# A change to a kernel

A Trainium2 kernel in Tile for eight cores. Each change is traced through the code before it is run; then its result is given, and at the end why.

## The inputs

From the reference program:

~~~python
kernel_name = 'mk_sandwich_d1_jaxref_r4_72d827'
_drawn_inputs = setup_float32
def setup_float32(seed: int=0):
    np.random.seed(seed)
    _w = jnp.asarray
    def _L0_attn_setup():
        import jax, jax.numpy as jnp
        import numpy as np
        D_MODEL = 256
        NUM_HEADS = 16
        D_H = D_MODEL // NUM_HEADS
        BATCH, SEQ = (4, 512)
        key = jax.random.key(0)
        kx, kq, kk, kv, ko = jax.random.split(key, 5)
        sigma = (2.0 / (D_MODEL + D_MODEL)) ** 0.5
        def trunc(k):
            return jax.random.truncated_normal(k, -3.0, 3.0, (D_MODEL, D_MODEL), dtype=jnp.float32) * sigma
        return {'x': jax.random.normal(kx, (BATCH, SEQ, D_MODEL), dtype=jnp.float32), 'Wq': trunc(kq), 'Wk': trunc(kk), 'Wv': trunc(kv), 'Wo': trunc(ko)}
    _L0_attn_in = _L0_attn_setup()
    def _L0_ffn_setup():
        import jax, jax.numpy as jnp
        import numpy as np
        ALPHA = 1.702
        LIMIT = 7.0
        TOP_K = 2
        key = jax.random.key(0)
        ks = jax.random.split(key, 4)
        B, S, H, E, I = (2, 256, 256, 8, 512)
        return {'hidden_states': jax.random.normal(ks[0], (B, S, H), jnp.float32), 'router_weight': jax.random.normal(ks[1], (E, H), jnp.float32), 'router_bias': jnp.zeros((E,), jnp.float32), 'gate_up_proj': jax.random.normal(ks[2], (E, H, 2 * I), jnp.float32) * 0.02, 'gate_up_bias': jnp.zeros((E, 2 * I), jnp.float32), 'down_proj': jax.random.normal(ks[3], (E, I, H), jnp.float32) * 0.02, 'down_bias': jnp.zeros((E, H), jnp.float32)}
    _L0_ffn_in = _L0_ffn_setup()
    _d = {'L0_attn_x': _L0_attn_in['x'], 'L0_attn_Wq': _L0_attn_in['Wq'], 'L0_attn_Wk': _L0_attn_in['Wk'], 'L0_attn_Wv': _L0_attn_in['Wv'], 'L0_attn_Wo': _L0_attn_in['Wo'], 'L0_ffn_router_weight': _L0_ffn_in['router_weight'], 'L0_ffn_router_bias': _L0_ffn_in['router_bias'], 'L0_ffn_gate_up_proj': _L0_ffn_in['gate_up_proj'], 'L0_ffn_gate_up_bias': _L0_ffn_in['gate_up_bias'], 'L0_ffn_down_proj': _L0_ffn_in['down_proj'], 'L0_ffn_down_bias': _L0_ffn_in['down_bias']}
    _x0 = _d['L0_attn_x']
    _d['L0_attn_x'] = jax.random.normal(jax.random.fold_in(jax.random.key(0), 1), (8, 1024, 256), dtype=_x0.dtype)
    del _x0
    return _d
def setup_float32(seed=0):
    import zlib
    import numpy as np
    out = dict(_drawn_inputs(seed))
    spreads = {'L0_ffn_router_bias': (0.0, 0.486),
     'L0_ffn_gate_up_bias': (0.0, 0.1),
     'L0_ffn_down_bias': (0.0, 0.1)}
    factors = {}
    for name, (base, spread) in spreads.items():
        noise = np.random.default_rng([zlib.crc32(name.encode()), seed]).standard_normal(out[name].shape)
        drawn = base * np.exp(spread * noise) if base else spread * noise
        out[name] = jnp.asarray(drawn.astype(out[name].dtype))
    for name, factor in factors.items():
        out[name] = (out[name] * factor).astype(out[name].dtype)
    return out
def setup_inputs():
    return {k: jnp.asarray(v).astype(jnp.bfloat16) for k, v in setup_float32(0).items()}
~~~

## The kernel

This version passes the check below.

~~~python
import concourse.bass as bass
import concourse.tile as tile
from concourse import mybir
from contextlib import ExitStack
BF = mybir.dt.bfloat16
F32 = mybir.dt.float32
U32 = mybir.dt.uint32
I32 = mybir.dt.int32
ALU = mybir.AluOpType
AF = mybir.ActivationFunctionType
PSUM = bass.MemoryType.PSUM
ET = mybir.EngineType
AXX = mybir.AxisListType.X
EPS = 1e-5
GLU2_MAX = 13.999906
G = 128
def input_shard_spec():
    return {"L0_attn_x": (("core_a", "core_b", "hbm"), None, None)}
def kernel(tc, ins, outs):
    nc = tc.nc
    x_in = ins["L0_attn_x"]
    out = outs[0]
    V_, S_, P_, T_ = nc.vector, nc.scalar, nc.gpsimd, nc.tensor
    with ExitStack() as st:
        cp = st.enter_context(tc.tile_pool(name="const", bufs=1))
        wk = st.enter_context(tc.tile_pool(name="work", bufs=2))
        ps = st.enter_context(tc.tile_pool(name="ps", bufs=1, space=PSUM))
        def psum(tag, bufs, dt=F32, n=512):
            n = n if dt == F32 else 2 * n
            return ps.tile([128, n], dt, name=tag, tag=tag, bufs=bufs)
        sc_tile = lambda dt=F32: psum("sc", 2, dt, 1024)
        at_tile = lambda dt=F32: psum("at", 1, dt)
        gu_tile = lambda dt=F32: psum("gu", 2, dt)
        o_tile = lambda: psum("o", 1)
        x_sb = cp.tile([128, 8, 256], BF, name="x_sb")
        wraw = {}
        xt_tile = lambda: wk.tile([128, 16, 256], BF, name="xt", tag="xt", bufs=1)
        wr = xt_tile()
        for i, nm in enumerate(("Wq", "Wk", "Wv", "Wo")):
            wraw[nm] = wr[:, 2 * i:2 * i + 2, :]
        def wload(eng, nm):
            eng.dma_start(out=wraw[nm], in_=ins["L0_attn_" + nm][:, :].rearrange("(a p) i -> p a i", p=128))
        def xload(eng, t, n):
            eng.dma_start(out=x_sb[:, t:t + n, :], in_=x_in[0, 128 * t:128 * (t + n), :].rearrange("(t p) f -> p t f", p=128))
        xload(nc.sync, 0, 2)
        xload(S_, 2, 2)
        wload(nc.sync, "Wq")
        wload(S_, "Wk")
        wload(nc.sync, "Wv")
        wload(S_, "Wo")
        xload(nc.sync, 4, 4)
        ones = cp.tile([128, 128], BF, name="ones")
        V_.memset(ones[:], 1.0)
        ident = cp.tile([128, 128], BF, name="ident")
        P_.affine_select(out=ident[:], in_=ones[:], pattern=[[1, 128]], compare_op=ALU.is_equal,
                         fill=0.0, base=0, channel_multiplier=-1)
        nhalf = cp.tile([128, 8], F32, name="nhalf")
        V_.memset(nhalf[:], -0.5)
        groups = [(0, 4), (4, 3)]
        xsd, ysd = [], []
        for gi, (t0, T) in enumerate(groups):
            NT = 2 * T + 7
            xsd.append(nc.dram_tensor(f"xs{gi}", [NT * G, 256], BF))
            ysd.append(nc.dram_tensor(f"ys{gi}", [NT * G, 256], BF))
        rw = cp.tile([128, 256], BF, name="rw")
        rb = cp.tile([128, 8], BF, name="rb")
        db = cp.tile([128, 256], BF, name="db")
        row0 = cp.tile([128, 128], BF, name="row0")
        upper = cp.tile([128, 128], BF, name="upper")
        iota8 = cp.tile([128, 8], F32, name="iota8")
        iota16 = cp.tile([128, 16], F32, name="iota16")
        eG = cp.tile([128, 8], F32, name="eG")
        thr = cp.tile([128, 8], F32, name="thr")
        iotap = cp.tile([128, 1], F32, name="iotap")
        is127 = cp.tile([128, 1], F32, name="is127")
        ones8 = cp.tile([128, 8], F32, name="ones8")
        eoh = cp.tile([128, 8], BF, name="eoh")
        zer = cp.tile([128, 256], BF, name="zer")
        Wg = cp.tile([128, 8, 2, 1024], BF, name="Wg")
        Wd = cp.tile([128, 8, 4, 256], BF, name="Wd")
        def late_loads():
            P_.memset(rw[:], 0.0)
            nc.sync.dma_start(out=rw[0:8, :], in_=ins["L0_ffn_router_weight"][:, :])
            P_.memset(rb[:], 0.0)
            nc.sync.dma_start(out=rb[0:1, :], in_=ins["L0_ffn_router_bias"][:].rearrange("(a e) -> a e", a=1))
            P_.memset(db[:], 0.0)
            nc.sync.dma_start(out=db[0:8, :], in_=ins["L0_ffn_down_bias"][:, :])
            V_.tensor_scalar(out=db[0:8, :], in0=db[0:8, :], scalar1=2.0, scalar2=None, op0=ALU.mult)
            P_.memset(zer[:], 0.0)
            gup = ins["L0_ffn_gate_up_proj"]
            for e in range(8):
                nc.sync.dma_start(out=Wg[:, e, :, :], in_=gup[e, :, :].rearrange("(k p) n -> p k n", p=128))
            for e in range(0, 8, 2):
                nc.sync.dma_start(out=Wd[:, e:e + 2, :, :], in_=ins["L0_ffn_down_proj"][e:e + 2, :, :].rearrange("e (k p) n -> p e k n", p=128))
            for gi, (t0, T) in enumerate(groups):
                NT = 2 * T + 7
                nc.sync.dma_start(out=xsd[gi][:, :].rearrange("(n p) f -> p n f", p=128), in_=zer[:].unsqueeze(1).to_broadcast([128, NT, 256]))
        def late_consts():
            P_.affine_select(out=row0[:], in_=ones[:], pattern=[[0, 128]], compare_op=ALU.is_equal,
                             fill=0.0, base=0, channel_multiplier=1)
            P_.affine_select(out=upper[:], in_=ones[:], pattern=[[1, 128]], compare_op=ALU.is_gt,
                             fill=0.0, base=0, channel_multiplier=-1)
            P_.iota(iota8[:], pattern=[[1, 8]], base=0, channel_multiplier=0, allow_small_or_imprecise_dtypes=True)
            P_.iota(iota16[:], pattern=[[1, 16]], base=0, channel_multiplier=0, allow_small_or_imprecise_dtypes=True)
            P_.iota(eG[:], pattern=[[G, 8]], base=0, channel_multiplier=0, allow_small_or_imprecise_dtypes=True)
            P_.iota(thr[:], pattern=[[G, 8]], base=G, channel_multiplier=0, allow_small_or_imprecise_dtypes=True)
            P_.iota(iotap[:], pattern=[[0, 1]], base=0, channel_multiplier=1, allow_small_or_imprecise_dtypes=True)
            P_.memset(ones8[:], 1.0)
            V_.tensor_scalar(out=is127[:], in0=iotap[:], scalar1=127.0, scalar2=None, op0=ALU.is_equal)
            V_.tensor_scalar(out=eoh[:], in0=iota8[:], scalar1=iotap[:], scalar2=None, op0=ALU.is_equal)
        def fold_bias():
            gup = ins["L0_ffn_gate_up_proj"]
            for q in range(2):
                bc = xt_tile()[:].rearrange("p (e a) f -> p e (a f)", e=4)
                nc.sync.dma_start(out=bc, in_=gup[4 * q:4 * q + 4, 255:256, :].rearrange("e o n -> o e n").to_broadcast([128, 4, 1024]))
                for e in range(4):
                    V_.tensor_tensor(out=Wg[:, 4 * q + e, :, :], in0=Wg[:, 4 * q + e, :, :], in1=bc[:, e, :].unsqueeze(1).to_broadcast([128, 2, 1024]), op=ALU.subtract)
                    yield
            nc.sync.dma_start(out=Wg[127:128, :, 1, :], in_=ins["L0_ffn_gate_up_bias"][:, :].rearrange("(o e) n -> o e n", o=1))
            V_.tensor_scalar(out=Wg[96:128, :, 1, 512:1024], in0=Wg[96:128, :, 1, 512:1024], scalar1=is127[96:128, :], scalar2=None, op0=ALU.add)
            yield
        def rstd_of(o, var, T):
            ve = wk.tile([128, T], F32, name="ve", tag=f"ve{T}")
            P_.tensor_scalar(out=ve[:], in0=var, scalar1=EPS, scalar2=None, op0=ALU.add)
            P_.tensor_tensor(out=o, in0=ve[:], in1=nhalf[:, 0:T], op=ALU.pow)
        def stats(src, mv_slice):
            s6 = wk.tile([128, 6], F32, name="s6", tag="s6", bufs=4)
            V_.bn_stats(out=s6[:], in_=src)
            V_.bn_aggr(out=mv_slice, in_=s6[:])
        mv = cp.tile([128, 8, 2], F32, name="mv1")
        rs1 = cp.tile([128, 8], F32, name="rs1")
        xn = cp.tile([128, 8, 256], BF, name="xn")
        xnT = cp.tile([128, 2, 1024], BF, name="xnT")
        WT = {}
        for nm in ("Wq", "Wk"):
            WT[nm] = cp.tile([128, 2, 16, 32], BF, name="T" + nm)
            V_.memset(WT[nm][:], 0.0)
        for nm in ("Wv", "Wo"):
            WT[nm] = cp.tile([128, 2, 256], BF, name="T" + nm)
        QT = [cp.tile([128, 1024], BF, name=f"QT{g}") for g in range(4)]
        KT = [cp.tile([128, 1024], BF, name=f"KT{g}") for g in range(4)]
        V = cp.tile([128, 8, 16, 32], BF, name="V")
        def ln1(t0, n):
            for t in range(t0, t0 + n):
                stats(x_sb[:, t, :], mv[:, t, :])
            rstd_of(rs1[:, t0:t0 + n], mv[:, t0:t0 + n, 1], n)
            for t in range(t0, t0 + n):
                V_.tensor_scalar(out=xn[:, t, :], in0=x_sb[:, t, :], scalar1=mv[:, t, 0:1], scalar2=rs1[:, t:t + 1],
                                 op0=ALU.subtract, op1=ALU.mult)
        def wtrans(nm):
            p = gu_tile(BF)
            for a in range(2):
                for k in range(2):
                    c = (k * 2 + a) * 128
                    T_.transpose(p[:, c:c + 128], wraw[nm][:, a, 128 * k:128 * k + 128], ident[:])
            if nm in ("Wq", "Wk"):
                V_.tensor_copy(out=WT[nm][:, :, :, 0:16], in_=p[:, 0:512].rearrange("p (k h d) -> p k h d", k=2, h=16))
            elif nm == "Wv":
                S_.copy(WT[nm][:], p[:, 0:512].rearrange("p (k o) -> p k o", k=2))
            else:
                mo = wk.tile([128, 2], F32, name="mo", tag="mo", bufs=1)
                pv = p[:, 0:512].rearrange("p (k o) -> p k o", k=2)
                V_.reduce_sum(out=mo[:], in_=pv, axis=AXX)
                V_.tensor_scalar(out=mo[:], in0=mo[:], scalar1=1.0 / 256, scalar2=None, op0=ALU.mult)
                for k in range(2):
                    V_.tensor_scalar(out=WT[nm][:, k, :], in0=pv[:, k, :], scalar1=mo[:, k:k + 1], scalar2=None, op0=ALU.subtract)
        def xtrans(hf):
            p = sc_tile(BF)
            for k in range(2):
                for t in range(4):
                    c = k * 1024 + 128 * t
                    T_.transpose(p[:, c:c + 128], xn[:, 4 * hf + t, 128 * k:128 * k + 128], ident[:])
            V_.tensor_copy(out=xnT[:, :, 512 * hf:512 * hf + 512], in_=p[:].rearrange("p (k q) -> p k q", k=2)[:, :, 0:512])
        def proj(hf, g):
            q = slice(512 * hf, 512 * hf + 512)
            for nm, dst in (("Wq", QT), ("Wk", KT)):
                p = gu_tile()
                for k in range(2):
                    T_.matmul(p[:], lhsT=WT[nm][:, k, 4 * g:4 * g + 4, :].rearrange("p a b -> p (a b)"), rhs=xnT[:, k, q], start=k == 0, stop=k == 1)
                if nm == "Wq" or hf == 1:
                    V_.tensor_copy(out=dst[g][:, q], in_=p[:])
                else:
                    S_.copy(dst[g][:, q], p[:])
        def vproj(t):
            p = at_tile()
            for u in range(2):
                for k in range(2):
                    T_.matmul(p[:, 256 * u:256 * u + 256], lhsT=xnT[:, k, 128 * (t + u):128 * (t + u) + 128], rhs=WT["Wv"][:, k, :],
                              start=k == 0, stop=k == 1)
            V_.tensor_copy(out=V[:, t:t + 2, :, 0:16], in_=p[:].rearrange("p (u h d) -> p u h d", u=2, h=16))
        ln1(0, 2)
        ln1(2, 2)
        wtrans("Wq")
        wtrans("Wk")
        xtrans(0)
        proj(0, 0)
        wtrans("Wv")
        P_.memset(V[:, 0:4, :, :], 0.0)
        P_.memset(V[:, 0:4, :, 16:17], 1.0)
        vproj(0)
        vproj(2)
        late_loads()
        for g in range(1, 4):
            proj(0, g)
        rwT = cp.tile([128, 2, 8], BF, name="rwT")
        x1 = cp.tile([128, 8, 256], F32, name="x1")
        h = cp.tile([128, 8, 256], BF, name="h")
        hT = cp.tile([128, 2, 1024], BF, name="hT")
        oTs = {q0: cp.tile([128, 4, n], BF, name=f"oT{q0}") for q0, n in ((0, 512), (512, 384), (896, 128))}
        def attn(q0, nq):
            w = 512 if nq > 256 else nq
            nkp = 512 // w
            oT = oTs[q0]
            nkb = (q0 + nq) // 128
            lag = []
            def pv(g, op, P, kbs, kb0):
                for kb in kbs:
                    lo = max(0, 128 * kb - q0)
                    for j in range(4):
                        T_.matmul(op[32 * j:32 * j + 32, lo:nq], lhsT=V[:, kb, 4 * g + j, :], rhs=P[:, j, kb - kb0, lo:nq],
                                  start=kb == 0, stop=kb == nkb - 1, tile_position=(0, 32 * j))
                if kbs[-1] == nkb - 1:
                    V_.tensor_copy(out=oT[:, g, :], in_=op[:, 0:nq])
            for g in range(4):
                op = o_tile()
                for kb0 in range(0, nkb, nkp):
                    kbs = list(range(kb0, min(nkb, kb0 + nkp)))
                    Pf = wk.tile([128, 2048], BF, name="P", tag="P", bufs=3)
                    P = Pf[:, 0:nkp * 4 * nq].rearrange("p (a k q) -> p a k q", k=nkp, a=4)
                    lo = max(0, 128 * kb0 - q0)
                    for h0 in (0, 2):
                        s = sc_tile()
                        sv = s[:].rearrange("p (a k q) -> p a k q", k=nkp, a=2)
                        for kb in kbs:
                            for j in (h0, h0 + 1):
                                T_.matmul(sv[:, j - h0, kb - kb0, lo:nq], lhsT=KT[g][32 * j:32 * j + 32, 128 * kb:128 * kb + 128],
                                          rhs=QT[g][32 * j:32 * j + 32, q0 + lo:q0 + nq], start=True, stop=True, tile_position=(32 * j, 0))
                        S_.activation(P[:, h0:h0 + 2, 0:len(kbs), lo:nq], sv[:, :, 0:len(kbs), lo:nq], AF.Exp, scale=0.25)
                        if h0 == 0:
                            yield
                    for kb in kbs:
                        lo = max(0, 128 * kb - q0)
                        if 128 * kb >= q0:
                            P_.affine_select(out=P[:, :, kb - kb0, lo:lo + 128], in_=P[:, :, kb - kb0, lo:lo + 128],
                                             pattern=[[0, 4], [1, 128]], compare_op=ALU.is_ge, fill=0.0, base=0, channel_multiplier=-1)
                    lag.append((g, op, P, kbs, kb0))
                    if len(lag) > 1:
                        pv(*lag.pop(0))
                    yield
            while lag:
                pv(*lag.pop(0))
            yield
        def post(q0, nq):
            T = nq // 128
            oT = oTs[q0]
            for ta in range(0, T, 2):
                n = min(2, T - ta)
                tt = q0 // 128 + ta
                pt = gu_tile if ta else at_tile
                p = pt(BF)
                for u in range(n):
                    for g in range(4):
                        T_.transpose(p[:, 512 * u + 128 * g:512 * u + 128 * g + 128], oT[:, g, 128 * (ta + u):128 * (ta + u) + 128], ident[:])
                pv = p[:, 0:512 * n].rearrange("p (h d) -> p h d", d=32)
                rc = wk.tile([128, 16 * n], F32, name="rc", tag=f"rc{n}")
                V_.reciprocal(out=rc[:], in_=pv[:, :, 16])
                on = wk.tile([128, 16 * n, 16], BF, name="on", tag=f"on{n}")
                V_.tensor_tensor(out=on[:], in0=pv[:, :, 0:16], in1=rc[:].unsqueeze(2).to_broadcast([128, 16 * n, 16]), op=ALU.mult)
                yield
                p2 = pt(BF)
                for u in range(n):
                    for k in range(2):
                        T_.transpose(p2[:, 256 * u + 128 * k:256 * u + 128 * k + 128], on[:, 16 * u + 8 * k:16 * u + 8 * k + 8, :].rearrange("p a b -> p (a b)"), ident[:])
                onT = wk.tile([128, 256 * n], BF, name="onT", tag=f"onT{n}")
                V_.tensor_copy(out=onT[:], in_=p2[:, 0:256 * n])
                yield
                p3 = pt()
                mv2 = wk.tile([128, n, 2], F32, name="mv2", tag=f"mv2_{n}")
                for u in range(n):
                    for k in range(2):
                        T_.matmul(p3[:, 256 * u:256 * u + 256], lhsT=onT[:, 256 * u + 128 * k:256 * u + 128 * k + 128], rhs=WT["Wo"][:, k, :], start=k == 0, stop=k == 1)
                for u in range(n):
                    stats(p3[:, 256 * u:256 * u + 256], mv2[:, u, :])
                r = wk.tile([128, n], F32, name="r1", tag=f"r1{n}")
                rstd_of(r[:], mv2[:, :, 1], n)
                mv3 = wk.tile([128, n, 2], F32, name="mv3", tag=f"mv3_{n}")
                for u in range(n):
                    V_.scalar_tensor_tensor(out=x1[:, tt + u, :], in0=p3[:, 256 * u:256 * u + 256], scalar=r[:, u:u + 1], in1=x_sb[:, tt + u, :],
                                            op0=ALU.mult, op1=ALU.add)
                    stats(x1[:, tt + u, :], mv3[:, u, :])
                r2 = wk.tile([128, n], F32, name="r2", tag=f"r2{n}")
                rstd_of(r2[:], mv3[:, :, 1], n)
                for u in range(n):
                    V_.tensor_scalar(out=h[:, tt + u, :], in0=x1[:, tt + u, :], scalar1=mv3[:, u, 0:1], scalar2=r2[:, u:u + 1], op0=ALU.subtract, op1=ALU.mult)
                p4 = pt(BF)
                for u in range(n):
                    for k in range(2):
                        T_.transpose(p4[:, 256 * k + 128 * u:256 * k + 128 * u + 128], h[:, tt + u, 128 * k:128 * k + 128], ident[:])
                V_.tensor_copy(out=hT[:, :, 128 * tt:128 * tt + 128 * n], in_=p4[:, 0:512].rearrange("p (k q) -> p k q", k=2)[:, :, 0:128 * n])
                V_.memset(h[:, tt:tt + n, 255:256], 1.0)
                yield
        def route(t0, T):
            lg = at_tile()
            for t in range(T):
                o = lg[:, 8 * t:8 * t + 8]
                for k in range(2):
                    T_.matmul(o, lhsT=hT[:, k, 128 * (t0 + t):128 * (t0 + t) + 128], rhs=rwT[:, k, :], start=k == 0, stop=False)
                T_.matmul(o, lhsT=row0[:], rhs=rb[:], start=False, stop=True)
            ls = cp.tile([128, T, 8], F32, name=f"ls{t0}")
            V_.tensor_copy(out=ls[:], in_=lg[:, 0:8 * T].rearrange("p (t e) -> p t e", t=T))
            mx = cp.tile([128, T, 8], F32, name=f"mx{t0}")
            mi = cp.tile([128, T, 8], U32, name=f"mi{t0}")
            for t in range(T):
                V_.max(out=mx[:, t, :], in_=ls[:, t, :])
                V_.max_index(out=mi[:, t, :], in_max=mx[:, t, :], in_values=ls[:, t, :])
            i12 = cp.tile([128, 2, T], F32, name=f"i12{t0}")
            V_.tensor_copy(out=i12[:], in_=mi[:, :, 0:2].rearrange("p t c -> p c t"))
            M = cp.tile([128, 2, T, 8], F32, name=f"M{t0}")
            for c in range(2):
                V_.tensor_tensor(out=M[:, c, :, :], in0=iota8[:].unsqueeze(1).to_broadcast([128, T, 8]),
                                 in1=i12[:, c, :].unsqueeze(2).to_broadcast([128, T, 8]), op=ALU.is_equal)
            dl = cp.tile([128, T, 8], F32, name=f"dl{t0}")
            V_.tensor_tensor(out=dl[:], in0=mx[:], in1=mx[:, :, 0:1].to_broadcast([128, T, 8]), op=ALU.subtract)
            ex = cp.tile([128, T, 8], F32, name=f"ex{t0}")
            S_.activation(ex[:], dl[:], AF.Exp)
            sm = cp.tile([128, T], F32, name=f"sm{t0}")
            V_.reduce_sum(out=sm[:], in_=ex[:], axis=AXX)
            V_.tensor_scalar(out=sm[:], in0=sm[:], scalar1=2.0, scalar2=None, op0=ALU.mult)
            w = cp.tile([128, 2, T], F32, name=f"w{t0}")
            V_.reciprocal(out=w[:, 0, :], in_=sm[:])
            V_.tensor_tensor(out=w[:, 1, :], in0=w[:, 0, :], in1=ex[:, :, 1], op=ALU.mult)
            return M, w
        def slots(t0, T, M):
            ND = 2 * T - 1
            mb = cp.tile([128, T, 8], BF, name=f"mb{t0}")
            V_.tensor_tensor(out=mb[:], in0=M[:, 0, :, :], in1=M[:, 1, :, :], op=ALU.add)
            p = at_tile()
            for t in range(T):
                for tp in range(t):
                    T_.matmul(p[:, 8 * t:8 * t + 8], lhsT=ones[:], rhs=mb[:, tp, :], start=tp == 0, stop=False)
                T_.matmul(p[:, 8 * t:8 * t + 8], lhsT=upper[:], rhs=mb[:, t, :], start=t == 0, stop=True)
            for t in range(T):
                T_.matmul(p[:, 8 * T:8 * T + 8], lhsT=ones[:], rhs=mb[:, t, :], start=t == 0, stop=t == T - 1)
            R = cp.tile([128, T + 1, 8], F32, name=f"R{t0}")
            V_.tensor_copy(out=R[:], in_=p[:, 0:8 * T + 8].rearrange("p (t e) -> p t e", e=8))
            ovm = cp.tile([128, 8, T - 1], F32, name=f"ovm{t0}")
            V_.tensor_tensor(out=ovm[:], in0=R[:, T, :].unsqueeze(2).to_broadcast([128, 8, T - 1]),
                             in1=thr[:, 0:T - 1].unsqueeze(1).to_broadcast([128, 8, T - 1]), op=ALU.is_gt)
            ov = cp.tile([128, 8], F32, name=f"ov{t0}")
            V_.reduce_sum(out=ov[:], in_=ovm[:], axis=AXX)
            inc = cp.tile([128, 8], F32, name=f"inc{t0}")
            V_.tensor_tensor_scan(out=inc[:], data0=ones8[:], data1=ov[:], initial=0.0, op0=ALU.mult, op1=ALU.add)
            jm = cp.tile([128, ND, 8], F32, name=f"jm{t0}")
            V_.tensor_tensor(out=jm[:], in0=iota16[:, 0:ND].unsqueeze(2).to_broadcast([128, ND, 8]),
                             in1=inc[:].unsqueeze(1).to_broadcast([128, ND, 8]), op=ALU.is_ge)
            ej = cp.tile([128, ND], F32, name=f"ej{t0}")
            V_.reduce_sum(out=ej[:], in_=jm[:], axis=AXX)
            eji = cp.tile([128, ND], I32, name=f"eji{t0}")
            V_.tensor_scalar(out=eji[:], in0=ej[:], scalar1=7.0, scalar2=None, op0=ALU.min)
            de = cp.tile([128, 8], F32, name=f"de{t0}")
            V_.tensor_tensor(out=de[:], in0=inc[:], in1=ov[:], op=ALU.subtract)
            V_.tensor_scalar(out=de[:], in0=de[:], scalar1=float(G), scalar2=float(7 * G), op0=ALU.mult, op1=ALU.add)
            V_.tensor_tensor(out=de[:], in0=de[:], in1=eG[:], op=ALU.subtract)
            sm = cp.tile([128, T, 8], F32, name=f"slm{t0}")
            V_.scalar_tensor_tensor(out=sm[:], in0=R[:, 0:T, :], scalar=float(G), in1=de[:].unsqueeze(1).to_broadcast([128, T, 8]), op0=ALU.is_ge, op1=ALU.mult)
            V_.tensor_tensor(out=sm[:], in0=sm[:], in1=R[:, 0:T, :], op=ALU.add)
            V_.tensor_tensor(out=sm[:], in0=sm[:], in1=eG[:].unsqueeze(1).to_broadcast([128, T, 8]), op=ALU.add)
            ms = cp.tile([128, 2, T, 8], F32, name=f"ms{t0}")
            for c in range(2):
                V_.tensor_tensor(out=ms[:, c, :, :], in0=M[:, c, :, :], in1=sm[:], op=ALU.mult)
            sl = cp.tile([128, 2 * T], F32, name=f"sl{t0}")
            V_.reduce_sum(out=sl[:], in_=ms[:].rearrange("p c t e -> p (c t) e"), axis=AXX)
            idx = cp.tile([128, 2 * T], U32, name=f"idx{t0}")
            V_.tensor_copy(out=idx[:], in_=sl[:])
            eohd = cp.tile([128, ND], BF, name=f"eohd{t0}")
            V_.tensor_scalar(out=eohd[:], in0=ej[:], scalar1=7.0, scalar2=iotap[:], op0=ALU.min, op1=ALU.is_equal)
            return idx, eji, eohd
        def expert_up(xT, e, alloc, pool_mul):
            pr = alloc()
            for half in range(2):
                for m in range(4):
                    o = pr[half][:, 128 * m:128 * m + 128]
                    c = half * 512 + 128 * m
                    for k in range(2):
                        lw = Wg[:, e, k, c:c + 128] if isinstance(e, int) else Wg[:, bass.ds(e, 1), k, c:c + 128]
                        T_.matmul(o, lhsT=lw, rhs=xT[:, k, :], start=k == 0, stop=k == 1)
                if half == 0:
                    yield
            th = wk.tile([128, 512], BF, name="th", tag="th")
            S_.activation(th[:], pr[0], AF.Tanh, scale=0.851)
            a = wk.tile([128, 512], BF, name="a", tag="a")
            V_.scalar_tensor_tensor(out=a[:], in0=th[:], scalar=1.0, in1=pr[0], op0=ALU.add, op1=ALU.mult)
            u1 = wk.tile([128, 512], BF, name="u1", tag="u1")
            V_.tensor_scalar(out=u1[:], in0=pr[1], scalar1=-6.0, scalar2=8.0, op0=ALU.max, op1=ALU.min)
            act = wk.tile([128, 4, 128], BF, name="act", tag="act", bufs=3)
            av = act[:].rearrange("p a b -> p (a b)")
            if pool_mul:
                V_.tensor_scalar(out=a[:], in0=a[:], scalar1=GLU2_MAX, scalar2=None, op0=ALU.min)
                P_.tensor_tensor(out=av, in0=a[:], in1=u1[:], op=ALU.mult)
            else:
                V_.scalar_tensor_tensor(out=av, in0=a[:], scalar=GLU2_MAX, in1=u1[:], op0=ALU.min, op1=ALU.mult)
            return act
        def expert_down(act, e, eo, o):
            for k in range(4):
                rw_ = Wd[:, e, k, :] if isinstance(e, int) else Wd[:, bass.ds(e, 1), k, :]
                T_.matmul(o, lhsT=act[:, k, :], rhs=rw_, start=k == 0, stop=False)
            T_.matmul(o, lhsT=eo.to_broadcast([128, 128]), rhs=db[:], start=False, stop=True)
        res = cp.tile([128, 8, 256], BF, name="res")
        def finish(y, tt, n):
            mv4 = wk.tile([128, n, 2], F32, name="mv4", tag=f"mv4{n}")
            for u in range(n):
                stats(y[:, u, :], mv4[:, u, :])
            r = wk.tile([128, n], F32, name="r4", tag=f"r4{n}")
            rstd_of(r[:], mv4[:, :, 1], n)
            for u in range(n):
                ln = wk.tile([128, 256], F32, name="ln", tag="ln")
                V_.tensor_scalar(out=ln[:], in0=y[:, u, :], scalar1=mv4[:, u, 0:1], scalar2=r[:, u:u + 1], op0=ALU.subtract, op1=ALU.mult)
                V_.tensor_tensor(out=res[:, tt + u, :], in0=ln[:], in1=x1[:, tt + u, :], op=ALU.add)
        def gu_pair():
            a, b = gu_tile(), gu_tile()
            return a[:], b[:]
        def sparse(gi):
            t0, T = groups[gi]
            NT = 2 * T + 7
            xs, ys = xsd[gi], ysd[gi]
            M, w = route(t0, T)
            yield
            idx, eji, eohd = slots(t0, T, M)
            prev = []
            for t in range(T):
                for c in range(2):
                    i = P_.indirect_dma_start(out=xs[:, :], out_offset=bass.IndirectOffsetOnAxis(ap=idx[:, c * T + t:c * T + t + 1], axis=0),
                                              in_=h[:, t0 + t, :], in_offset=None)
                    for q in prev:
                        tc.declare_no_dep(i.ins, q.ins, reason="the slots of different assignments differ")
                    prev.append(i)
            xt = xt_tile()
            for j in range(0, NT, 4):
                n = min(4, NT - j)
                nc.sync.dma_start(out=xt[:, j:j + n, :], in_=xs[G * j:G * (j + n), :].rearrange("(n p) f -> p n f", p=128))
            _, vs = nc.values_load_multi_w_load_instructions(eji[0:1, 0:NT - 8], engines=[ET.PE], min_val=0, max_val=7)
            yield
            xTs = {}
            def trans(j):
                if j >= NT:
                    return
                n = min(2, NT - j)
                p = at_tile(BF)
                for u in range(n):
                    for k in range(2):
                        T_.transpose(p[:, 256 * u + 128 * k:256 * u + 128 * k + 128], xt[:, j + u, 128 * k:128 * k + 128], ident[:])
                xT = wk.tile([128, 2, 2, 128], BF, name="xT", tag="xT")
                S_.copy(xT[:, 0:n, :, :].rearrange("p u a b -> p (u a b)"), p[:, 0:256 * n])
                for u in range(n):
                    xTs[j + u] = xT[:, u, :, :]
            def back(j, act, e, eo):
                p = at_tile()
                expert_down(act, e, eo, p[:, 0:256])
                yt = wk.tile([128, 256], BF, name="yt", tag="yt", bufs=3)
                if j % 2:
                    V_.tensor_copy(out=yt[:], in_=p[:, 0:256])
                else:
                    S_.copy(yt[:], p[:, 0:256])
                nc.sync.dma_start(out=ys[G * j:G * j + G, :], in_=yt[:])
            pend = []
            trans(0)
            for j in range(NT):
                if j % 2 == 0:
                    trans(j + 2)
                e = j if j < 8 else vs[j - 8]
                eo = eoh[:, j:j + 1] if j < 8 else eohd[:, j - 8:j - 7]
                act = yield from expert_up(xTs.pop(j), e, gu_pair, True)
                yield
                pend.append((j, act, e, eo))
                if len(pend) > 1:
                    back(*pend.pop(0))
                    yield
            back(*pend.pop(0))
            yield
            for ta in range(0, T, 2):
                n = min(2, T - ta)
                y = wk.tile([128, n, 256], F32, name="y", tag=f"y{n}", bufs=1)
                for u in range(n):
                    t = ta + u
                    gt = wk.tile([128, 2, 256], BF, name="gt", tag="gt")
                    for c in range(2):
                        P_.indirect_dma_start(out=gt[:, c, :], out_offset=None, in_=ys[:, :],
                                              in_offset=bass.IndirectOffsetOnAxis(ap=idx[:, c * T + t:c * T + t + 1], axis=0))
                    V_.tensor_scalar(out=gt[:, 0, :], in0=gt[:, 0, :], scalar1=w[:, 0, t:t + 1], scalar2=None, op0=ALU.mult)
                    V_.scalar_tensor_tensor(out=y[:, u, :], in0=gt[:, 1, :], scalar=w[:, 1, t:t + 1], in1=gt[:, 0, :], op0=ALU.mult, op1=ALU.add)
                finish(y, t0 + ta, n)
            yield
        def dense(tt):
            M, w = route(tt, 1)
            wd = cp.tile([128, 8], F32, name="wd")
            V_.tensor_scalar(out=wd[:], in0=M[:, 0, 0, :], scalar1=w[:, 0, 0:1], scalar2=None, op0=ALU.mult)
            V_.scalar_tensor_tensor(out=wd[:], in0=M[:, 1, 0, :], scalar=w[:, 1, 0:1], in1=wd[:], op0=ALU.mult, op1=ALU.add)
            y = cp.tile([128, 1, 256], F32, name="yd")
            xT = cp.tile([128, 2, 128], BF, name="xTd")
            p = at_tile(BF)
            for k in range(2):
                T_.transpose(p[:, 128 * k:128 * k + 128], h[:, tt, 128 * k:128 * k + 128], ident[:])
            V_.tensor_copy(out=xT[:].rearrange("p a b -> p (a b)"), in_=p[:, 0:256])
            def sc_pair():
                s = sc_tile()
                return s[:, 0:512], s[:, 512:1024]
            def back(e, act):
                p = at_tile()
                expert_down(act, e, eoh[:, e:e + 1], p[:, 0:256])
                if e == 0:
                    V_.tensor_scalar(out=y[:, 0, :], in0=p[:, 0:256], scalar1=wd[:, e:e + 1], scalar2=None, op0=ALU.mult)
                else:
                    V_.scalar_tensor_tensor(out=y[:, 0, :], in0=p[:, 0:256], scalar=wd[:, e:e + 1], in1=y[:, 0, :], op0=ALU.mult, op1=ALU.add)
            pend = []
            for e in range(8):
                act = yield from expert_up(xT, e, sc_pair, False)
                pend.append((e, act))
                yield
                if len(pend) > 1:
                    back(*pend.pop(0))
                    yield
            back(*pend.pop(0))
            finish(y, tt, 1)
            send(tt, 1)
            yield
        def send(t0, T):
            ev = cp.tile([128, 8, T * 256], BF, name=f"every{t0}")
            with tc.collective(replica_groups=[list(range(8))], shared_outs=[ev[:]], sems=1) as cc:
                (recv,) = cc.sems
                cc.remote_dma_broadcast_einops(ev[:], res[:, t0:t0 + T, :].rearrange("p t f -> p (t f)"), remote_sem=recv, repeat="R p f -> S p R f")
                cc.wait_inc(recv, 16, acquire=[ev[:]])
            for r0 in range(0, 8, 4):
                for t in range(T):
                    nc.sync.dma_start(out=out[r0:r0 + 4, 128 * (t0 + t):128 * (t0 + t) + 128, :].rearrange("r p f -> p r f"),
                                      in_=ev[:, r0:r0 + 4, 256 * t:256 * t + 256])
        def side0():
            ln1(4, 4)
            xtrans(1)
            P_.memset(V[:, 4:8, :, :], 0.0)
            P_.memset(V[:, 4:8, :, 16:17], 1.0)
            late_consts()
            wtrans("Wo")
            p = gu_tile(BF)
            for k in range(2):
                T_.transpose(p[:, 128 * k:128 * k + 128], rw[:, 128 * k:128 * k + 128], ident[:])
            V_.tensor_copy(out=rwT[:], in_=p[:, 0:256].rearrange("p (k e) -> p k e", k=2)[:, :, 0:8])
            yield
            for g in range(4):
                proj(1, g)
                yield
            vproj(4)
            yield
            vproj(6)
            yield
            yield from fold_bias()
        def chain(*gs):
            for g in gs:
                yield from g
        def run(g):
            for _ in g:
                pass
        def weave(main, side, num, den):
            c = 0
            for _ in main:
                c += num
                while c >= den:
                    c -= den
                    next(side, None)
        s0 = side0()
        weave(attn(0, 512), s0, 1, 3)
        run(s0)
        run(post(0, 512))
        s1 = sparse(0)
        next(s1)
        next(s1)
        weave(attn(512, 384), s1, 1, 1)
        run(post(512, 384))
        s2 = sparse(1)
        next(s2)
        next(s2)
        weave(attn(896, 128), s1, 1, 1)
        run(post(896, 128))
        run(s1)
        s3 = dense(7)
        weave(s2, s3, 1, 3)
        send(0, 4)
        send(4, 3)
        run(s3)
~~~

## The check

Each version is built for the chip and then run in the instruction-level simulator with its race detector on. The run must end, and the outputs must be finite and agree with the reference within bounds. A version can fail by a data race, a semaphore race, a deadlock, NaN or inf, wrong values, a read of memory that it has not written, or a refusal by the build. The simulator fills memory that was never written with NaN and refuses most reads of bytes that still belong to an earlier tile. Tile gives a tile its slot at its first write; tiles of one tag take their slots in the order in which the code first writes them, while other ready work may be reordered; a deadlock over slots is found when the kernel is built.

## Change 1, to the kernel above

~~~diff
--- before.py
+++ after.py
@@ -56,7 +56,7 @@
                          fill=0.0, base=0, channel_multiplier=-1)
         nhalf = cp.tile([128, 8], F32, name="nhalf")
         V_.memset(nhalf[:], -0.5)
-        groups = [(0, 4), (4, 3)]
+        groups = [(1, 3), (4, 3)]
         xsd, ysd = [], []
         for gi, (t0, T) in enumerate(groups):
             NT = 2 * T + 7
@@ -78,6 +78,8 @@
         zer = cp.tile([128, 256], BF, name="zer")
         Wg = cp.tile([128, 8, 2, 1024], BF, name="Wg")
         Wd = cp.tile([128, 8, 4, 256], BF, name="Wd")
+        bcs = []
+        gup = ins["L0_ffn_gate_up_proj"]
         def late_loads():
             P_.memset(rw[:], 0.0)
             nc.sync.dma_start(out=rw[0:8, :], in_=ins["L0_ffn_router_weight"][:, :])
@@ -87,9 +89,11 @@
             nc.sync.dma_start(out=db[0:8, :], in_=ins["L0_ffn_down_bias"][:, :])
             V_.tensor_scalar(out=db[0:8, :], in0=db[0:8, :], scalar1=2.0, scalar2=None, op0=ALU.mult)
             P_.memset(zer[:], 0.0)
-            gup = ins["L0_ffn_gate_up_proj"]
-            for e in range(8):
-                nc.sync.dma_start(out=Wg[:, e, :, :], in_=gup[e, :, :].rearrange("(k p) n -> p k n", p=128))
+            for q in range(2):
+                for e in range(4 * q, 4 * q + 4):
+                    nc.sync.dma_start(out=Wg[:, e, :, :], in_=gup[e, :, :].rearrange("(k p) n -> p k n", p=128))
+                bcs.append(xt_tile()[:].rearrange("p (e a) f -> p e (a f)", e=4))
+                nc.sync.dma_start(out=bcs[q], in_=gup[4 * q:4 * q + 4, 255:256, :].rearrange("e o n -> o e n").to_broadcast([128, 4, 1024]))
             for e in range(0, 8, 2):
                 nc.sync.dma_start(out=Wd[:, e:e + 2, :, :], in_=ins["L0_ffn_down_proj"][e:e + 2, :, :].rearrange("e (k p) n -> p e k n", p=128))
             for gi, (t0, T) in enumerate(groups):
@@ -109,19 +113,17 @@
             V_.tensor_scalar(out=is127[:], in0=iotap[:], scalar1=127.0, scalar2=None, op0=ALU.is_equal)
             V_.tensor_scalar(out=eoh[:], in0=iota8[:], scalar1=iotap[:], scalar2=None, op0=ALU.is_equal)
         def fold_bias():
-            gup = ins["L0_ffn_gate_up_proj"]
             for q in range(2):
-                bc = xt_tile()[:].rearrange("p (e a) f -> p e (a f)", e=4)
-                nc.sync.dma_start(out=bc, in_=gup[4 * q:4 * q + 4, 255:256, :].rearrange("e o n -> o e n").to_broadcast([128, 4, 1024]))
                 for e in range(4):
-                    V_.tensor_tensor(out=Wg[:, 4 * q + e, :, :], in0=Wg[:, 4 * q + e, :, :], in1=bc[:, e, :].unsqueeze(1).to_broadcast([128, 2, 1024]), op=ALU.subtract)
+                    (P_ if e == 3 else V_).tensor_tensor(out=Wg[:, 4 * q + e, :, :], in0=Wg[:, 4 * q + e, :, :],
+                                                         in1=bcs[q][:, e, :].unsqueeze(1).to_broadcast([128, 2, 1024]), op=ALU.subtract)
                     yield
             nc.sync.dma_start(out=Wg[127:128, :, 1, :], in_=ins["L0_ffn_gate_up_bias"][:, :].rearrange("(o e) n -> o e n", o=1))
             V_.tensor_scalar(out=Wg[96:128, :, 1, 512:1024], in0=Wg[96:128, :, 1, 512:1024], scalar1=is127[96:128, :], scalar2=None, op0=ALU.add)
             yield
         def rstd_of(o, var, T):
             ve = wk.tile([128, T], F32, name="ve", tag=f"ve{T}")
-            P_.tensor_scalar(out=ve[:], in0=var, scalar1=EPS, scalar2=None, op0=ALU.add)
+            V_.tensor_scalar(out=ve[:], in0=var, scalar1=EPS, scalar2=None, op0=ALU.add)
             P_.tensor_tensor(out=o, in0=ve[:], in1=nhalf[:, 0:T], op=ALU.pow)
         def stats(src, mv_slice):
             s6 = wk.tile([128, 6], F32, name="s6", tag="s6", bufs=4)
@@ -202,11 +204,13 @@
         late_loads()
         for g in range(1, 4):
             proj(0, g)
+        wtrans("Wo")
+        late_consts()
         rwT = cp.tile([128, 2, 8], BF, name="rwT")
         x1 = cp.tile([128, 8, 256], F32, name="x1")
         h = cp.tile([128, 8, 256], BF, name="h")
         hT = cp.tile([128, 2, 1024], BF, name="hT")
-        oTs = {q0: cp.tile([128, 4, n], BF, name=f"oT{q0}") for q0, n in ((0, 512), (512, 384), (896, 128))}
+        oTs = {q0: cp.tile([128, 4, n], BF, name=f"oT{q0}") for q0, n in ((0, 128), (128, 384), (512, 384), (896, 128))}
         def attn(q0, nq):
             w = 512 if nq > 256 else nq
             nkp = 512 // w
@@ -416,6 +420,9 @@
                 ln = wk.tile([128, 256], F32, name="ln", tag="ln")
                 V_.tensor_scalar(out=ln[:], in0=y[:, u, :], scalar1=mv4[:, u, 0:1], scalar2=r[:, u:u + 1], op0=ALU.subtract, op1=ALU.mult)
                 V_.tensor_tensor(out=res[:, tt + u, :], in0=ln[:], in1=x1[:, tt + u, :], op=ALU.add)
+        def sc_pair():
+            s = sc_tile()
+            return s[:, 0:512], s[:, 512:1024]
         def gu_pair():
             a, b = gu_tile(), gu_tile()
             return a[:], b[:]
@@ -490,20 +497,17 @@
                     V_.scalar_tensor_tensor(out=y[:, u, :], in0=gt[:, 1, :], scalar=w[:, 1, t:t + 1], in1=gt[:, 0, :], op0=ALU.mult, op1=ALU.add)
                 finish(y, t0 + ta, n)
             yield
-        def dense(tt):
+        def dense(tt, alloc, pool_mul):
             M, w = route(tt, 1)
-            wd = cp.tile([128, 8], F32, name="wd")
+            wd = cp.tile([128, 8], F32, name=f"wd{tt}")
             V_.tensor_scalar(out=wd[:], in0=M[:, 0, 0, :], scalar1=w[:, 0, 0:1], scalar2=None, op0=ALU.mult)
             V_.scalar_tensor_tensor(out=wd[:], in0=M[:, 1, 0, :], scalar=w[:, 1, 0:1], in1=wd[:], op0=ALU.mult, op1=ALU.add)
-            y = cp.tile([128, 1, 256], F32, name="yd")
-            xT = cp.tile([128, 2, 128], BF, name="xTd")
+            y = cp.tile([128, 1, 256], F32, name=f"yd{tt}")
+            xT = cp.tile([128, 2, 128], BF, name=f"xTd{tt}")
             p = at_tile(BF)
             for k in range(2):
                 T_.transpose(p[:, 128 * k:128 * k + 128], h[:, tt, 128 * k:128 * k + 128], ident[:])
             V_.tensor_copy(out=xT[:].rearrange("p a b -> p (a b)"), in_=p[:, 0:256])
-            def sc_pair():
-                s = sc_tile()
-                return s[:, 0:512], s[:, 512:1024]
             def back(e, act):
                 p = at_tile()
                 expert_down(act, e, eoh[:, e:e + 1], p[:, 0:256])
@@ -513,7 +517,7 @@
                     V_.scalar_tensor_tensor(out=y[:, 0, :], in0=p[:, 0:256], scalar=wd[:, e:e + 1], in1=y[:, 0, :], op0=ALU.mult, op1=ALU.add)
             pend = []
             for e in range(8):
-                act = yield from expert_up(xT, e, sc_pair, False)
+                act = yield from expert_up(xT, e, alloc, pool_mul)
                 pend.append((e, act))
                 yield
                 if len(pend) > 1:
@@ -538,8 +542,6 @@
             xtrans(1)
             P_.memset(V[:, 4:8, :, :], 0.0)
             P_.memset(V[:, 4:8, :, 16:17], 1.0)
-            late_consts()
-            wtrans("Wo")
             p = gu_tile(BF)
             for k in range(2):
                 T_.transpose(p[:, 128 * k:128 * k + 128], rw[:, 128 * k:128 * k + 128], ident[:])
@@ -566,23 +568,26 @@
                 while c >= den:
                     c -= den
                     next(side, None)
-        s0 = side0()
-        weave(attn(0, 512), s0, 1, 3)
+        s0 = chain(post(0, 128), side0())
+        run(attn(0, 128))
+        weave(attn(128, 384), s0, 1, 1)
         run(s0)
-        run(post(0, 512))
-        s1 = sparse(0)
-        next(s1)
-        next(s1)
-        weave(attn(512, 384), s1, 1, 1)
+        run(post(128, 384))
+        sB = sparse(0)
+        next(sB)
+        next(sB)
+        f = chain(dense(0, gu_pair, False), sB)
+        weave(attn(512, 384), f, 1, 1)
         run(post(512, 384))
-        s2 = sparse(1)
-        next(s2)
-        next(s2)
-        weave(attn(896, 128), s1, 1, 1)
+        sC = sparse(1)
+        next(sC)
+        next(sC)
+        weave(attn(896, 128), f, 1, 1)
         run(post(896, 128))
-        run(s1)
-        s3 = dense(7)
-        weave(s2, s3, 1, 3)
+        run(f)
+        f = dense(7, sc_pair, False)
+        weave(sC, f, 1, 2)
         send(0, 4)
         send(4, 3)
-        run(s3)
+        run(f)
+        send(7, 1)
~~~

### Trace

1. Hunks in order.
- `groups` becomes `[(1, 3), (4, 3)]`: `xs0`/`ys0` shrink from 15 to 13 slot tiles.
- `late_loads` allocates two `xt` tiles (tag "xt", bufs=1), kept in `bcs`; `gup` moves outward.
- `fold_bias` reads `bcs[q]`; e == 3 runs on GpSimd.
- `ve` moves to VectorE.
- `wtrans("Wo")` and `late_consts()` move before attention.
- `oTs` is split 128/384/384/128.
- `sc_pair` moves out; `dense` takes `alloc, pool_mul`, with names by `tt`.
- The driver runs `attn(0,128)`, `attn(128,384)`, `dense(0)`, two sparse groups, `dense(7)`, and adds `send(7, 1)`.

2. Tag "xt", one slot. First writes in code order: `wr`, `bcs[0]`, `bcs[1]`, sB's `xt`, sC's `xt`. Could `bcs[0]` wait for ever, since `wtrans("Wo")`, the last reader of `wr`, is written after `late_loads()`? Its transposes need `wr`, `ident` and a "gu" slot. Earlier gu tiles are emptied by copies that need neither `bcs` nor Wg. So `wr` is released and `bcs[0]` gets the slot. `bcs[1]` needs the four subtractions of q=0, which need Wg[0..3] and `bcs[0]` only. Wd and the zero fills stand later on the sync queue but are other ready work and need not wait. sB's `xt` follows q=1. No cycle.

3. `fold_bias` on GpSimd: `Wg[:, 3]` and `bcs[q][:, 3, :]` are SBUF bf16, [128,2,1024], legal without PSUM. VectorE handles other e slices, and the later row-127 DMA overlaps both engines' writes as tracked accesses of tile Wg. The shared port, by the Trainium skill's SBUF page, only blocks one of the two engines. Timing only.

4. Moved constants. `late_consts` reads `ones`, set at the top, and writes `iotap` before `is127` and `eoh`. `post(0,128)` runs before `side0()` in the chain and reads `WT["Wo"]`, now written before. `rwT` is written in `side0`, drained by `run(s0)` before `route(1,3)`.

5. `attn(0,128)`: w=128, nkp=4, nkb=1. `sv` is [2,4,128]: 1024 floats, each head pair member in its own 2 KiB bank. P uses 4·4·128=2048 columns. kbs=[0], lo=0, masked; start and stop both hold at kb=0; `op` gets columns 0:128.

`attn(128,384)`: w=512, nkp=1, nkb=4. kb=0: lo=0, no mask (0 < 128). kb=1: lo=0, masked. kb=2: lo=128. kb=3: lo=256, columns 256:384 masked. Q columns 128:512, K blocks 0–3 and V blocks 0–3 all come from half 0. P is 1536 columns of 2048. Shapes hold.

6. `post(128,384)`: ta=0 gives tt=1, n=2; ta=2 gives tt=3, n=1; `oT` width 384 is covered. `post(0,128)` uses "at" with n=1. Each `at` tile is written and emptied without depending on a later tile of that tag.

7. Interleaved "gu" tiles. `expert_up` may be suspended after half 0, with `pr[0]` written and `pr[1]` not. Then `post(512,384)` writes four gu tiles for ta=2. `pr[0]` holds one slot; p, p2, p3, p4 pass through the other, or through that one too once tanh and the multiply have read `pr[0]`. Those readers do not depend on `pr[1]`, so the sequence drains.

8. Tag "act", bufs=3, in `weave(sC, f, 1, 2)`. Live could be S j-1, S j, D e-1, with D e wanting a fourth. The release comes from S `back(j-1)`: matmuls reading `act` j-1 and an `at` tile; neither needs D e. Mirror case: D e-1, D e, S j-1 live, S j wanting. `back(j-1)` of S or `back(e-1)` of D frees a slot, both on acts already written. In two main steps S cannot reach `back(j)` before D's next step. The `at` order between contains only these backs and `trans`. No cycle.

9. `dense(0, gu_pair, False)`: route names with t0=0, `wd0`, `yd0`, `xTd0` are new; `M` is [128,2,1,8]. `h[:,0]` has column 255 set to one by `post(0,128)`, matching the folded weights. The multiply takes SBUF `th` and one PSUM input, allowed. `res[:,0]` is written there, `res[:,1:4]` by sB, all before `send(0, 4)` since `run(f)` precedes it.

10. Slots at T=3: NT=13, ND=5, thresholds 128 and 256. An expert has at most 384 assignments, so at most two overflow tiles; 768 assignments give at most five. `iota16[:, 0:5]` and `eohd` of five match `vs` of NT-8=5.

11. Space, bytes per partition, 32-byte padding. Const up to `zer` 7008; Wg and Wd 49152; mv1, rs1, xn, xnT 8288; WT 6144; Q, K, V 24576; rwT, x1, h, hT, oT 24608; res 4096; three `every` tags 32768; route 1536+640; slots 1920; dense 3136: 163872. Work: xt and P 20480; ve, s6, mo 352; rc, on, onT 6528; post statistics 512; th, a, u1, act 9216; mv4, r4, ln 2304; xT, yt, y, gt 8704: 48096. Sum 211968 against about 212,800 (224−16 KiB less small reserves). It fits by about 850; the former total by the same count is 210528.

12. `send`. The unchanged end of `dense` still calls `send(tt, 1)`, so tile 0 goes out there and again in `send(0, 4)`; tile 7 goes twice with `send(7, 1)`. Does a second "every7" collide? Its name gives the same one-buffer slot, so it waits for the first tile's output DMAs. Could a peer write early? `shared_outs=[ev[:]]` declares the landing buffer to the collective, whose ready signals peers wait for, so the second broadcast follows each receiver's acquisition. `out` rows are written twice with identical data, and the overlap is a tracked WAW, as xs relies on for fill, scatter and load. "every0" is 4 KiB first, then 16 KiB, sized to the larger. All cores issue the same order: 0, 0–3, 4–6, 7, 7. Redundant, not wrong. The collective's internals are not printed.

13. `ve` on VectorE reads fp32 `mv` strided, legal; GpSimd `pow` then reads it across an ordered edge.

14. Weighing: the riskiest accesses are the repeated "every0"/"every7" broadcasts, closed by `shared_outs=[ev[:]]` with `cc.wait_inc(recv, 16, acquire=[ev[:]])`; next the space margin of under 1 KiB and the early `bcs` tiles. No printed line leads to a failure; the forecast is that it passes.

Verdict before the run: it passes the check (chance of passing: 70 in 100).

### Result

The version passed the check.

## Why change 1 passed

A near version read memory that it had not written, or went out of bounds:

~~~text
concourse.bass_interp.WorkerFailure: Worker process crashed during simulation: 1 (exit code 1), 2 (exit code 1), 3 (exit code 1), 4 (exit code 1), 5 (exit code 1), 6 (exit code 1), 7 (exit code 1), 8 (exit code 1)
Worker 1 raised RuntimeError: Attempt to read data for sbuf tensor TWo_143 (id: 34) accessed memory that's uninitialized
(The other workers' errors are in this exception's `raised`, and on stderr.)
~~~

From that version to this one:

~~~diff
--- before.py
+++ after.py
@@ -205,4 +205,6 @@
         for g in range(1, 4):
             proj(0, g)
+        wtrans("Wo")
+        late_consts()
         rwT = cp.tile([128, 2, 8], BF, name="rwT")
         x1 = cp.tile([128, 8, 256], F32, name="x1")
@@ -541,6 +543,4 @@
             P_.memset(V[:, 4:8, :, :], 0.0)
             P_.memset(V[:, 4:8, :, 16:17], 1.0)
-            late_consts()
-            wtrans("Wo")
             p = gu_tile(BF)
             for k in range(2):
~~~

The near version broke at the new early `post(0, 128)`. The driver builds `s0 = chain(post(0, 128), side0())`, and `chain` exhausts one generator before it starts the next. So the whole of `post` is traced before the first line of `side0`. In `post`, `p3` is a matmul with `rhs=WT["Wo"][:, k, :]`. The only writes to that tile are the subtractions in the last branch of `wtrans`, reached by `wtrans("Wo")`. This version calls it after the `proj(0, g)` loop, before any attention, so the write is traced first and the matmul depends on it.

The near version still had `wtrans("Wo")` inside `side0`. Its run stopped with an uninitialized read of `TWo_143`, the tile named `"T" + nm` for "Wo": the message names the read tile, and `p3` is its only reader. The rule comes from the code's order and the message: a read traced before its tile's first write has no write to depend on. In the earlier passing kernel the call also stood in `side0`, but `run(s0)` drained it before `run(post(0, 512))`. `late_consts()` moved as well; `post` reads nothing that it makes.

On a chip. No chip run of this version is shown, and a pass in the simulator leaves that open.

The trace in hindsight. The forecast was right. Step 4 decided it: `post(0,128)` precedes `side0()` in the chain and "reads `WT["Wo"]`, now written before". Step 14 ranked the broadcasts and the space margin as riskiest and left this access out. Recounted: 211968 bytes against about 212,800, margin about 850; former total 210528; 40 remaining `sC` steps give `dense(7)` 20 of its 24, so the send order 0, 0–3, 4–6, 7, 7 in step 12 holds. Step 12 rested on collective internals that are not printed. The pass settles, for the checker, the repeated "every0" and "every7" sends, the early `bcs` tiles and the slot orders of steps 7 and 8.

To carry over. When a consumer generator is moved to the front of a chain, list each tile that it reads and check that its producer is traced earlier, not in a generator that the chain starts later.
